# Retuning the ranks that order work inside each step of the layer-1 attention pipeline

A Trainium2 kernel in raw Bass, reviewed for correctness before it was run.

## The reference

~~~python
import numpy as np
import jax
import jax.numpy as jnp
def _softmax(x, axis=-1):
    return jax.nn.softmax(x, axis=axis)
def _gelu(x):
    return jax.nn.gelu(x, approximate=True)
def _silu(x):
    return jax.nn.silu(x)
def _sigmoid(x):
    return jax.nn.sigmoid(x)
def _layernorm(x, axis=-1, eps=1e-05):
    m = jnp.mean(x, axis=axis, keepdims=True)
    v = jnp.var(x, axis=axis, keepdims=True)
    return (x - m) / jnp.sqrt(v + eps)
def _scatter_add(tgt, idx, src, axis=0):
    return tgt.at[idx].add(src)
def _segment_sum(src, seg, n):
    return jax.ops.segment_sum(src, seg, n)
kernel_name = 'mk_seq_preln_d2_jaxref_r4_888953'
def setup_inputs(seed: int=0):
    np.random.seed(seed)
    _w = jnp.asarray
    def _L0_attn_setup():
        import jax, jax.numpy as jnp
        import numpy as np
        import math
        B, N, E, D = (4, 2048, 256, 64)
        key = jax.random.key(seed)
        kx, kq, kk, kv, ko = jax.random.split(key, 5)
        x = jax.random.normal(kx, (B, N, E), dtype=jnp.float32)
        wq = jnp.sign(jax.random.normal(kq, (D, E), dtype=jnp.float32)) / math.sqrt(E)
        wk = jnp.sign(jax.random.normal(kk, (D, E), dtype=jnp.float32)) / math.sqrt(E)
        wv = jnp.sign(jax.random.normal(kv, (D, E), dtype=jnp.float32)) / math.sqrt(E)
        wo = jnp.sign(jax.random.normal(ko, (E, D), dtype=jnp.float32)) / math.sqrt(D)
        return {'x': x, 'wq': wq, 'wk': wk, 'wv': wv, 'wo': wo}
    _L0_attn_in = _L0_attn_setup()
    def _L0_ffn_setup():
        import jax, jax.numpy as jnp
        import numpy as np
        HIDDEN = 256
        N_EXPERTS = 8
        TOP_K = 2
        INTER = 352
        N_SHARED = 2
        SCALE = 1.0
        key = jax.random.key(seed)
        ks = jax.random.split(key, 9)
        s_h = 1.0 / np.sqrt(HIDDEN)
        s_i = 1.0 / np.sqrt(INTER)
        x = jax.random.normal(ks[0], (2, 512, HIDDEN), dtype=jnp.float32)
        gate_w = jax.random.uniform(ks[1], (N_EXPERTS, HIDDEN), jnp.float32, -s_h, s_h)
        wg = jax.random.uniform(ks[2], (N_EXPERTS, HIDDEN, INTER), jnp.float32, -s_h, s_h)
        wu = jax.random.uniform(ks[3], (N_EXPERTS, HIDDEN, INTER), jnp.float32, -s_h, s_h)
        wd = jax.random.uniform(ks[4], (N_EXPERTS, INTER, HIDDEN), jnp.float32, -s_i, s_i)
        si = INTER * N_SHARED
        s_si = 1.0 / np.sqrt(si)
        swg = jax.random.uniform(ks[5], (HIDDEN, si), jnp.float32, -s_h, s_h)
        swu = jax.random.uniform(ks[6], (HIDDEN, si), jnp.float32, -s_h, s_h)
        swd = jax.random.uniform(ks[7], (si, HIDDEN), jnp.float32, -s_si, s_si)
        return {'x': x, 'gate_w': gate_w, 'wg': wg, 'wu': wu, 'wd': wd, 'swg': swg, 'swu': swu, 'swd': swd}
    _L0_ffn_in = _L0_ffn_setup()
    def _L1_attn_setup():
        import jax, jax.numpy as jnp
        import numpy as np
        EMB = 256
        HEADS = 16
        WINDOW = 128
        key = jax.random.key(seed)
        ks = jax.random.split(key, 9)
        B, N = (2, 512)
        s = 0.02
        f32 = jnp.float32
        return {'x': jax.random.normal(ks[0], (B, N, EMB), dtype=f32), 'Wq': jax.random.normal(ks[1], (EMB, EMB), dtype=f32) * s, 'bq': jnp.zeros((EMB,), dtype=f32), 'Wk': jax.random.normal(ks[2], (EMB, EMB), dtype=f32) * s, 'bk': jnp.zeros((EMB,), dtype=f32), 'Wv': jax.random.normal(ks[3], (EMB, EMB), dtype=f32) * s, 'bv': jnp.zeros((EMB,), dtype=f32), 'Wp': jax.random.normal(ks[4], (EMB, EMB), dtype=f32) * s, 'bp': jnp.zeros((EMB,), dtype=f32)}
    _L1_attn_in = _L1_attn_setup()
    def _L1_ffn_setup():
        import jax, jax.numpy as jnp
        import numpy as np
        D = 256
        H = 1024
        E = 8
        B, N = (2, 512)
        key = jax.random.key(seed)
        ks = jax.random.split(key, 5)
        x = jax.random.normal(ks[0], (B, N, D), dtype=jnp.float32)
        W1 = jax.random.normal(ks[1], (E, D, H), dtype=jnp.float32) / np.sqrt(D)
        W2 = jax.random.normal(ks[2], (E, H, D), dtype=jnp.float32) / np.sqrt(H)
        Wg = jax.random.normal(ks[3], (D, E), dtype=jnp.float32) / np.sqrt(D)
        bg = jax.random.normal(ks[4], (E,), dtype=jnp.float32) * 0.01
        return {'x': x, 'W1': W1, 'W2': W2, 'Wg': Wg, 'bg': bg}
    _L1_ffn_in = _L1_ffn_setup()
    _d = {'L0_attn_x': _L0_attn_in['x'], 'L0_attn_wq': _L0_attn_in['wq'], 'L0_attn_wk': _L0_attn_in['wk'], 'L0_attn_wv': _L0_attn_in['wv'], 'L0_attn_wo': _L0_attn_in['wo'], 'L0_ffn_gate_w': _L0_ffn_in['gate_w'], 'L0_ffn_wg': _L0_ffn_in['wg'], 'L0_ffn_wu': _L0_ffn_in['wu'], 'L0_ffn_wd': _L0_ffn_in['wd'], 'L0_ffn_swg': _L0_ffn_in['swg'], 'L0_ffn_swu': _L0_ffn_in['swu'], 'L0_ffn_swd': _L0_ffn_in['swd'], 'L1_attn_Wq': _L1_attn_in['Wq'], 'L1_attn_bq': _L1_attn_in['bq'], 'L1_attn_Wk': _L1_attn_in['Wk'], 'L1_attn_bk': _L1_attn_in['bk'], 'L1_attn_Wv': _L1_attn_in['Wv'], 'L1_attn_bv': _L1_attn_in['bv'], 'L1_attn_Wp': _L1_attn_in['Wp'], 'L1_attn_bp': _L1_attn_in['bp'], 'L1_ffn_W1': _L1_ffn_in['W1'], 'L1_ffn_W2': _L1_ffn_in['W2'], 'L1_ffn_Wg': _L1_ffn_in['Wg'], 'L1_ffn_bg': _L1_ffn_in['bg']}
    _x0 = _d['L0_attn_x']
    _d['L0_attn_x'] = jax.random.normal(jax.random.fold_in(jax.random.key(seed), 1), (8, 512, 256), dtype=_x0.dtype)
    del _x0
    return _d
def reference(L0_attn_x, L0_attn_wq, L0_attn_wk, L0_attn_wv, L0_attn_wo, L0_ffn_gate_w, L0_ffn_wg, L0_ffn_wu, L0_ffn_wd, L0_ffn_swg, L0_ffn_swu, L0_ffn_swd, L1_attn_Wq, L1_attn_bq, L1_attn_Wk, L1_attn_bk, L1_attn_Wv, L1_attn_bv, L1_attn_Wp, L1_attn_bp, L1_ffn_W1, L1_ffn_W2, L1_ffn_Wg, L1_ffn_bg):
    def _L0_attn_ref(x, wq, wk, wv, wo):
        import jax, jax.numpy as jnp
        import numpy as np
        import math
        B, N, E, D = (4, 2048, 256, 64)
        Q = jnp.einsum('bne,de->bnd', x, wq)
        K = jnp.einsum('bne,de->bnd', x, wk)
        V = jnp.einsum('bne,de->bnd', x, wv)
        energy = jnp.einsum('bnd,bne->bde', K, V)
        context = jnp.einsum('bnd,bde->bne', Q, energy)
        context = context * jnp.asarray(math.sqrt(3.0 / D), dtype=context.dtype)
        out = jnp.einsum('bnd,ed->bne', context, wo)
        return out
    def _L0_ffn_ref(x, gate_w, wg, wu, wd, swg, swu, swd):
        import jax, jax.numpy as jnp
        import numpy as np
        HIDDEN = 256
        N_EXPERTS = 8
        TOP_K = 2
        INTER = 352
        N_SHARED = 2
        SCALE = 1.0
        B, S, H = x.shape
        xf = x.reshape(-1, H)
        T = xf.shape[0]
        logits = xf.astype(jnp.float32) @ gate_w.astype(jnp.float32).T
        scores = jax.nn.softmax(logits, axis=-1)
        topw, topi = jax.lax.top_k(scores, TOP_K)
        denom = topw.sum(axis=-1, keepdims=True) + 1e-20
        topw = topw / denom * SCALE
        wdense = jnp.zeros((T, N_EXPERTS), jnp.float32).at[jnp.arange(T)[:, None], topi].set(topw)
        hg = jnp.einsum('th,ehi->eti', xf, wg)
        hu = jnp.einsum('th,ehi->eti', xf, wu)
        eo = jnp.einsum('eti,eih->eth', jax.nn.silu(hg) * hu, wd)
        y = jnp.einsum('te,eth->th', wdense, eo)
        shared = jax.nn.silu(xf @ swg) * (xf @ swu) @ swd
        return (y + shared).reshape(B, S, H)
    def _L1_attn_ref(x, Wq, bq, Wk, bk, Wv, bv, Wp, bp):
        import jax, jax.numpy as jnp
        import numpy as np
        EMB = 256
        HEADS = 16
        WINDOW = 128
        B, N, E = x.shape
        H = HEADS
        d = E // H
        def proj(W, b):
            y = jnp.einsum('bne,fe->bnf', x, W) + b
            return y.reshape(B, N, H, d).transpose(0, 2, 1, 3)
        q = proj(Wq, bq)
        k = proj(Wk, bk)
        v = proj(Wv, bv)
        energy = jnp.einsum('bhqd,bhkd->bhqk', q, k)
        idx = jnp.arange(N)
        out_of_window = jnp.abs(idx[:, None] - idx[None, :]) > WINDOW
        fmin = jnp.finfo(jnp.float32).min
        energy = jnp.where(out_of_window, fmin, energy)
        scaling = jnp.sqrt(jnp.float32(E))
        att = jax.nn.softmax(energy / scaling, axis=-1)
        out = jnp.einsum('bhqk,bhkd->bhqd', att, v)
        out = out.transpose(0, 2, 1, 3).reshape(B, N, E)
        return jnp.einsum('bne,fe->bnf', out, Wp) + bp
    def _L1_ffn_ref(x, W1, W2, Wg, bg):
        import jax, jax.numpy as jnp
        import numpy as np
        D = 256
        H = 1024
        E = 8
        B, N = (2, 512)
        b, n, d = x.shape
        e = Wg.shape[1]
        xf = x.reshape(b * n, d)
        logits = xf @ Wg + bg
        one_hot = jax.nn.one_hot(jnp.argmax(logits, axis=-1), e, dtype=x.dtype)
        h = jax.nn.gelu(jnp.einsum('td,edh->eth', xf, W1), approximate=True)
        y = jnp.einsum('eth,ehd->etd', h, W2)
        out = jnp.einsum('etd,te->td', y, one_hot)
        return out.reshape(b, n, d)
    x = L0_attn_x
    x = x + _L0_attn_ref(_layernorm(x, axis=-1), L0_attn_wq, L0_attn_wk, L0_attn_wv, L0_attn_wo)
    x = x + _L0_ffn_ref(_layernorm(x, axis=-1), L0_ffn_gate_w, L0_ffn_wg, L0_ffn_wu, L0_ffn_wd, L0_ffn_swg, L0_ffn_swu, L0_ffn_swd)
    x = x + _L1_attn_ref(_layernorm(x, axis=-1), L1_attn_Wq, L1_attn_bq, L1_attn_Wk, L1_attn_bk, L1_attn_Wv, L1_attn_bv, L1_attn_Wp, L1_attn_bp)
    x = x + _L1_ffn_ref(_layernorm(x, axis=-1), L1_ffn_W1, L1_ffn_W2, L1_ffn_Wg, L1_ffn_bg)
    return x
_drawn_inputs = setup_inputs
def setup_inputs(seed=0):
    import zlib
    import numpy as np
    out = dict(_drawn_inputs(seed))
    spreads = {'L1_attn_bq': (0.0, 2.0),
     'L1_attn_bk': (0.0, 2.0),
     'L1_attn_bv': (0.0, 0.8),
     'L1_attn_bp': (0.0, 2.0)}
    factors = {'L0_ffn_gate_w': 8.0,
     'L0_ffn_wg': 8.0,
     'L0_ffn_wu': 8.0,
     'L0_ffn_wd': 8.0,
     'L0_ffn_swg': 8.0,
     'L0_ffn_swu': 8.0,
     'L0_ffn_swd': 8.0,
     'L1_attn_Wq': 8.0,
     'L1_attn_Wk': 8.0,
     'L1_attn_Wv': 8.0,
     'L1_attn_Wp': 8.0,
     'L1_ffn_W1': 6.672,
     'L1_ffn_W2': 5.999,
     'L1_ffn_Wg': 6.311,
     'L1_ffn_bg': 8.0}
    for name, (base, spread) in spreads.items():
        noise = np.random.default_rng([zlib.crc32(name.encode()), seed]).standard_normal(out[name].shape)
        drawn = base * np.exp(spread * noise) if base else spread * noise
        out[name] = jnp.asarray(drawn.astype(out[name].dtype))
    for name, factor in factors.items():
        out[name] = (out[name] * factor).astype(out[name].dtype)
    return out
~~~

## The kernel before

This version passed the check below.

Parts that the change does not touch are left out, as marked.

~~~python
from contextlib import ExitStack
import concourse.bass as bass
from concourse import mybir
F32 = mybir.dt.float32
F32R = mybir.dt.float32r
BF16 = mybir.dt.bfloat16
I32 = mybir.dt.int32
ALU = mybir.AluOpType
ACT = mybir.ActivationFunctionType
AX = mybir.AxisListType
P = 128
B, N, E = 8, 512, 256
TPB = N // P
NT = B * TPB
EC = E // P
D0 = 64
NX = 8
TOP0, TOP1 = 2, 1
INTER = 352
SI = 704
HID = 1024
NBLK0 = NT * TOP0 + NX - 1
NBLK1 = NT * TOP1 + NX - 1
H, DH = 16, 16
G = 4
SLOT = 64
EPS = 1e-5
MASKED = -3.0e38
# ... lines 29 to 67 left out
def build(nc, a, out):
    ctx = ExitStack()
    with ctx:
        def sb(name, shape, dt=F32):
            return ctx.enter_context(nc.sbuf_tensor(name, shape, dt))
        def sem(name):
            return ctx.enter_context(nc.semaphore(name))
        def channel(name):
            return [sem(name), 0]
        X = sb("X", [P, NT, E])
        ARENA = 32768
# ... lines 79 to 115 left out
        normed = [nc.dram_tensor(f"normed{l}", [NT * P, E], F32, kind="Internal").ap() for l in range(2)]
        resid = nc.dram_tensor("resid", [NT * P, E], F32, kind="Internal").ap()
        results = nc.dram_tensor("results", [NBLK0 * P, E], F32, kind="Internal").ap()
        psum = ctx.enter_context(nc.psum_tensor("psum", [P, 8, 512], F32))
# ... lines 120 to 146 left out
        DC = 3
        IC = [P, P, INTER - 2 * P]
        wd0 = carve(arena, 11264, NX, DC, E)
        sgu = carve(arena, 17408, EC, 2, SI)
        SC = [P] * 5 + [SI - 5 * P]
# ... lines 152 to 500 left out
        def invert(l, ring, at, kept):
            top, nblk = (TOP0, TOP1)[l], (NBLK0, NBLK1)[l]
            CH = 4
# ... lines 504 to 569 left out
        NC = len(SC)
# ... lines 571 to 634 left out
        A_STEPS = [norm_stats, a_norm, a_turn, a_qkv, a_energy, a_fold, a_out, norm_stats, m_norm, m_turn, m_gate]
        PACE, LEAD = 3, 11
# ... lines 637 to 764 left out
        ROWS_S, ROWS_T = 3 * DH, 3 * DH + 2
        NG = H // G
# ... lines 767 to 779 left out
        O_BANK = banks([7])
# ... lines 781 to 867 left out
                k = act.mark(lambda e: e.activation(dst[:, p, :], psum[:, bk, :], ACT.Copy))
            else:
                k = dve.mark(lambda e: e.tensor_copy(dst[:, p, :], psum[:, bk, :]))
            s_banks.give(bk, k)
            return m, k
        def u_cols(u, of, i):
            b, g = divmod(u, NG)
            p = 2 * g + i
            qs = ct[b]["q"]
            pe.wait(*ct[b]["rows"])
            lane = act if of == "k" else dve
            lane.wait(*cols_readers.get(g, ()))
            if of == "k":
                m, k = rows_to_cols(lambda t: k_rows[:, t, p * P:(p + 1) * P], p, kT, lane)
                if p == H // 2 - 1:
                    k_ring.give(ct[b]["k"], m)
            else:
                m, k = rows_to_cols(lambda t: q_rows[:, qs, t, p * P:(p + 1) * P], p, qT, lane)
            un[u].setdefault("cols", []).append(k)
        cols_readers = {}
        def u_scores(u, i, hd):
            b, g = divmod(u, NG)
            lo, hi = window(i)
            w, off = hi - lo, i * P - lo
            pe.wait(*un[u]["cols"])
            p, r = 2 * g + hd // 2, SLOT * (hd % 2)
            bk = s_banks.take(pe)
            m = pe.mark(lambda e: e.matmul(
                psum[:, bk, 0:w], qT[r:r + ROWS_S, p, i * P:(i + 1) * P], kT[r:r + ROWS_S, p, lo:hi],
                start=True, stop=True))
            js = masked_ring.take(dve)
            dve.wait(m)
            k = dve.mark(lambda e: e.tensor_tensor_reduce(
                masked[:, js, 0:w], psum[:, bk, 0:w], mask[:, P - off:P - off + w], 1.0, MASKED,
                ALU.add, ALU.max, mx[:, b % 2, i, G * g + hd:G * g + hd + 1]))
            masked_ring.give(js, k)
            s_banks.give(bk, k)
            un[u]["mx"] = k
        def u_maxima(u):
            b, g = divmod(u, NG)
            qs = ct[b]["q"]
            m_in = mx[:, b % 2, :, G * g:G * g + G]
            rows_of = q_rowsv[:, qs, :, G * g:G * g + G, :]
            dve.wait(un[u]["mx"])
            k = dve.mark(lambda e: e.tensor_scalar(rows_of[:, :, :, ROWS_S], m_in, -1.0, None, ALU.mult))
            dve.wait(k)
            k = dve.mark(lambda e: e.scalar_tensor_tensor(
                rows_of[:, :, :, ROWS_S + 1], m_in, -1.0, rows_of[:, :, :, ROWS_S].bitcast(F32), ALU.mult, ALU.subtract))
            un[u]["maxima"] = k
        def u_cols_again(u, i):
            b, g = divmod(u, NG)
            p = 2 * g + i
            qs = ct[b]["q"]
            pe.wait(un[u]["maxima"])
            m, k = rows_to_cols(lambda t: q_rows[:, qs, t, p * P:(p + 1) * P], p, qT, act)
            if p == H // 2 - 1:
                q_ring.give(qs, m)
            un[u].setdefault("cols2", []).append(k)
        def u_exp(u, j, hd):
            b, g = divmod(u, NG)
            lo, hi = window(j)
            w = hi - lo
            if hd == 0:
                un[u]["pT", j] = pT_ring.take(act)
            s = un[u]["pT", j]
            pe.wait(*un[u]["cols2"])
            p, r = 2 * g + hd // 2, SLOT * (hd % 2)
            bk = s_banks.take(pe)
            m = pe.mark(lambda e: e.matmul(
                psum[:, bk, 0:w], kT[r:r + ROWS_T, p, j * P:(j + 1) * P], qT[r:r + ROWS_T, p, lo:hi],
                start=True, stop=True))
            act.wait(m)
            k = act.mark(lambda e: e.activation(
                pT[:, s, hd, 0:w], psum[:, bk, 0:w], ACT.Exp, scale=1.0 / E ** 0.5))
            s_banks.give(bk, k)
            if hd < G - 1:
                return
            if j == TPB - 1:
                cols_readers[g] = (m,)
            pool.wait(k)
            if j > 0:
                k = pool.mark(lambda e: e.affine_select(
                    out=pT[:, s, :, 0:P], in_=pT[:, s, :, 0:P], compare_op=ALU.is_ge, fill=0.0, base=0,
                    pattern=[[0, G], [1, P]], channel_multiplier=-1))
            if j < TPB - 1:
                k = pool.mark(lambda e: e.affine_select(
                    out=pT[:, s, :, w - P:w], in_=pT[:, s, :, w - P:w], compare_op=ALU.is_ge, fill=0.0, base=0,
                    pattern=[[0, G], [-1, P]], channel_multiplier=1))
            un[u]["pT", j] = s, k
        def u_values(u, j):
            b, g = divmod(u, NG)
            lo, hi = window(j)
            s, k = un[u]["pT", j]
            vs = ct[b]["v"]
            if j == 0:
                un[u]["o"] = O_BANK.take(pe)
            bk = un[u]["o"]
            pe.wait(k, ct[b]["k_v"])
            for hh in range(G):
                emit = lambda e, hh=hh: e.matmul(
                    psum[32 * hh:32 * hh + 32, bk, lo:hi], v32[:, vs, j, G * g + hh, :], pT[:, s, hh, 0:hi - lo],
                    start=(j == 0), stop=(j == TPB - 1), skip_group_check=True)
                m = pe.mark(emit) if hh == G - 1 else pe.do(emit)
            pT_ring.give(s, m)
            if j == TPB - 1:
                if g == NG - 1:
                    v_ring.give(vs, m)
                oT_ring.take(act)
                act.wait(m)
                k = act.mark(lambda e: e.activation(oT, psum[:, bk, :], ACT.Copy))
                O_BANK.give(bk, k)
                un[u]["oT"] = k
        def u_out(u):
            b, g = divmod(u, NG)
            pe.wait(un[u]["oT"])
            bk = s_banks.take(pe)
            for t in range(TPB):
                emit = lambda e, t=t: e.transpose(psum[:, bk, t * P:(t + 1) * P], oT[:, t * P:(t + 1) * P], ident[:, :])
                m = pe.mark(emit) if t == TPB - 1 else pe.do(emit)
            oT_ring.give(0, m)
            if g == 0:
                o_ring.take(dve)
            v = psum[:, bk, :].rearrange("p (t h f) -> p t h f", t=TPB, h=G)
            rec_ring.take(dve)
            dve.wait(m)
            k = dve.mark(lambda e: e.reciprocal(rec, v[:, :, :, DH]))
            dve.wait(k)
            k = dve.mark(lambda e: e.tensor_tensor(
                o[:, :, G * DH * g:G * DH * (g + 1)].rearrange("p t (h d) -> p t h d", h=G), v[:, :, :, 0:DH],
                rec.rearrange("p t (h i) -> p t h i", i=1).broadcast_to([P, TPB, G, DH]), ALU.mult))
            s_banks.give(bk, k)
            rec_ring.give(0, k)
            ct[b]["o"] = k
        def c_project(b, c):
            pe.wait(ct[b]["o"])
            if c == 0:
                oT2_ring.take(act)
            bk = s_banks.take(pe)
            for t in range(TPB):
                emit = lambda e, t=t: e.transpose(
                    psum[:, bk, t * P:(t + 1) * P], o[:, t, c * P:(c + 1) * P], ident[:, :])
                m = pe.mark(emit) if t == TPB - 1 else pe.do(emit)
            act.wait(m)
            k = act.mark(lambda e: e.activation(oT2[:, c, :], psum[:, bk, :], ACT.Copy))
            s_banks.give(bk, k)
            if c == EC - 1:
                o_ring.give(0, m)
            ct[b]["oT2"] = k
        def c_residual(b, half):
            pe.wait(ct[b]["oT2"])
            bk = s_banks.take(pe)
            for t in (2 * half, 2 * half + 1):
                for c in range(EC):
                    emit = lambda e, t=t, c=c: e.matmul(
                        psum[:, bk, (t % 2) * E:(t % 2 + 1) * E], oT2[:, c, t * P:(t + 1) * P], w_p[:, c, :],
                        start=(c == 0), stop=(c == EC - 1))
                    m = pe.mark(emit) if t % 2 and c else pe.do(emit)
            t0 = b * TPB + 2 * half
            dve.wait(m, k_resid[t0])
            k = dve.mark(lambda e: e.tensor_tensor(
                X[:, t0:t0 + 2, :].rearrange("p t c -> p (t c)"), X[:, t0:t0 + 2, :].rearrange("p t c -> p (t c)"),
                psum[:, bk, :], ALU.add))
            s_banks.give(bk, k)
            k_resid[t0] = k_resid[t0 + 1] = k
            if half == 0:
                return
            oT2_ring.give(0, m)
            ct[b]["projected"] = (m,)
            sp.wait(k)
            ct[b]["stored"] = sp.dma(c_resid, lambda e: e.dma_start(
                resid.rearrange("(b t p) c -> p b t c", p=P, t=TPB)[:, b, :, :], X[:, b * TPB:(b + 1) * TPB, :]))
        def d_norm(b, *tiles):
            c_norm(b, *tiles)
            if tiles[-1] == TPB - 1:
                s, k = ct[b]["xn"]
                ct[b]["xn4"] = s, k, keep_normed(1, b, s, k)
        def d_turn(b):
            s, k, ct[b]["kept"] = ct[b]["xn4"]
            xs = xnT_ring.take(act)
            dve.wait(*xnT_ring.readers.get(xs, ()))
            ct[b]["xnT4"] = xs, transpose_batch(s, k, xnT[:, xs, :, :], s_banks, xn_ring, ct[b]["kept"])
        def d_gate(b):
            xs, ks = ct[b]["xnT4"]
            m, ct[b]["gate"] = gate(1, b, xnT[:, xs, :, :], ks, s_banks)
            xnT_ring.give(xs, m)
        k_w = {}
        def load_expert(x):
            sp.wait(*arena_free(x))
            sp.dma(c_w1[x], lambda e: e.dma_start(w1[:, x, :, :], a["w1"][x].rearrange("(c p) n -> p c n", p=P)))
            k_w[x] = sp.dma(c_w1[x], lambda e: e.dma_start(w2[:, x, :, :], a["w2"][x].rearrange("(c p) n -> p c n", p=P)))
        def arena_free(x):
            if x < 2:
                return q_ring.readers[x]
            if x == 2:
                return k_ring.readers[0]
            if x in (3, 4):
                return cols_readers[NG - 1]
            return v_ring.readers[0] + v_ring.readers[1] + (ct[B - 1]["projected"] if x == NX - 1 else ())
        NU = B * NG
        cc = {}
        LOW = -2
        R_COLS, R_EXP, R_VAL, R_AGAIN, D_AGAIN, R_OUT, R_PROJ, D_PROJ, R_QKV = 0.7, 0.5, 2.8, 1.9, 1, 2.7, 1.7, 1, 2.6
        PRE = 4 * NG
        for b in range(B):
            s0 = (b - 1) * PRE - 1
            for i in range(TPB * TOP0):
                t, j = b * TPB + i // TOP0, i % TOP0
                at(cc, s0 - 1 + i, 9, fetch, t, j)
                at(cc, s0 + i, 8, add_fetched, t, j)
                if j == TOP0 - 1:
                    at(cc, s0 + i, 8.5, tile_stats, t)
            at(cc, s0 + 7, 9, norm_scale, b)
            at(cc, s0 + 8, 7, c_norm, b, 0, 1)
            at(cc, s0 + 9, 7, c_norm, b, 2, 3)
            at(cc, s0 + 10, 1.6, c_turn, b)
            for t in range(TPB):
                at(cc, s0 + 11 + t, R_QKV, c_qkv, b, t)
                at(cc, s0 + 12 + t, LOW, c_low, b, t)
        for u in range(NU):
            b, g = divmod(u, NG)
            for n, (of, i) in enumerate((("k", 0), ("k", 1), ("q", 0), ("q", 1))):
                at(cc, 4 * u - 2, n + R_COLS, u_cols, u, of, i)
            for i in range(TPB):
                for hd in range(G):
                    at(cc, 4 * u + i, hd, u_scores, u, i, hd)
                    at(cc, 4 * (u + 1) + i + 1, hd + R_EXP, u_exp, u, i, hd)
                at(cc, 4 * (u + 1) + i + 3, R_VAL, u_values, u, i)
            at(cc, 4 * (u + 1), -1, u_maxima, u)
            for i in range(2):
                at(cc, 4 * (u + 1), R_AGAIN + i * D_AGAIN, u_cols_again, u, i)
            at(cc, 4 * (u + 1) + 7, R_OUT, u_out, u)
            if g == NG - 1:
                s1 = 4 * (u + 1) + 8
                for c in range(EC):
                    at(cc, s1, R_PROJ + D_PROJ * c, c_project, b, c)
                for half in range(TPB // 2):
                    at(cc, s1 + 1, R_PROJ + D_PROJ * half, c_residual, b, half)
                for t in range(TPB):
                    at(cc, s1 + 1 + t // 2, 8, tile_stats, b * TPB + t)
                at(cc, s1 + 2, 9, norm_scale, b)
                at(cc, s1 + 3, 7, d_norm, b, 0, 1)
                at(cc, s1 + 4, 7, d_norm, b, 2, 3)
                at(cc, s1 + 5, 1.6, d_turn, b)
                at(cc, s1 + 5, 9, d_gate, b)
        end = 4 * NU
        at(cc, end - 4, 10, load_expert, 2)
        at(cc, end - 12, 10, load_expert, (B - 2) % 2)
        at(cc, end + 1, 10, load_expert, (B - 1) % 2)
        for x in (3, 4):
            at(cc, end + 5, 10, load_expert, x)
        for x in (5, 6, 7):
            at(cc, end + 10, 10, load_expert, x)
        run(cc)
        for _ in find_rows(1, ct[B - 1]["gate"], s_banks, 4096, 0, [ct[b]["kept"] for b in (B - 2, B - 1)]):
            pass
        k_expert1, k_token1 = found["expert", 1], found["token", 1]
        def experts1():
            h = carve(work, 0, 2, HID)
            hT = carve(work, 2048, 2, HID)
            xs = carve(work, 4096, 3, E)
            xsT = carve(work, 4864, 2, E)
            xr = carve(work, 5376, 4, E)
            y = carve(work, 6400, 3, E)
            rx, rt, rh, ra, rr, ry = (Ring(list(range(n))) for n in (3, 2, 2, 2, 4, 3))
            x_banks, u_banks, t_banks, o_banks = banks([6]), banks([(0, 1), (2, 3)]), banks([(4, 5)]), banks([7])
            it = [dict() for _ in range(NBLK1)]
            k_done = {}
            kept = [k_token1, k_expert1, ct[B - 1]["stored"]] + [ct[b]["kept"] for b in (B - 2, B - 1)]
            HC = HID // P
            def load(b):
                it[b]["xs"] = load_rows(1, b, rx, xs, kept)
            def load_residual(b):
                s = rr.take(pool)
                it[b]["xr"] = s, pool.dma(c_xrow[s], lambda e: e.indirect_dma_start(
                    out=xr[:, s, :], out_offset=None, in_=resid,
                    in_offset=bass.IndirectOffsetOnAxis(ap=token_of[:, 1, b:b + 1], axis=0)))
            def turn(b):
                it[b]["xsT"] = turn_rows(*it[b]["xs"], xs, xsT, x_banks, rt, rx)
            def up(b):
                q, k = it[b]["xsT"]
                pe.wait(k, k_w[min(b, NX - 1)], k_expert1)
                pair = u_banks.take(pe)
                def emit_up(e):
                    x = e.value_load(blk_expert[0:1, 1, b:b + 1], min_val=0, max_val=NX - 1)
                    for u in range(2):
                        for c in range(EC):
                            m = e.matmul(psum[:, pair[u], :], xsT[:, q, c * P:(c + 1) * P],
                                         w1[:, bass.ds(x, 1), c, u * N:(u + 1) * N],
                                         start=(c == 0), stop=(c == EC - 1))
                    return m
                m = pe.mark(emit_up)
                rt.give(q, m)
                s = rh.take(act)
                act.wait(m)
                k = act.mark(lambda e: e.activation(
                    h[:, s, :], psum[:, pair[0]:pair[0] + 2, :].rearrange("p a n -> p (a n)"), ACT.Gelu_apprx_tanh))
                u_banks.give(pair, k)
                it[b]["h"] = s, k
            def turn_h(b):
                s, k = it[b]["h"]
                pe.wait(k)
                pair = t_banks.take(pe)
                for c in range(HC):
                    emit = lambda e, c=c: e.transpose(psum[:, pair[c // 4], (c % 4) * P:(c % 4 + 1) * P],
                                                      h[:, s, c * P:(c + 1) * P], ident[:, :])
                    m = pe.mark(emit) if c % 4 == 3 else pe.do(emit)
                    if c == 3:
                        m0 = m
                rh.give(s, m)
                q = ra.take(dve)
                dve.wait(m0)
                kd = dve.mark(lambda e: e.tensor_copy(hT[:, q, 0:N], psum[:, pair[0], :]))
                dve.wait(m)
                kd = dve.mark(lambda e: e.tensor_copy(hT[:, q, N:2 * N], psum[:, pair[1], :]))
                t_banks.give(pair, kd)
                it[b]["hT"] = q, kd
            def down(b):
                q, k = it[b]["hT"]
                pe.wait(k)
                bk = o_banks.take(pe)
                def emit_down(e):
                    x = e.value_load(blk_expert[0:1, 1, b:b + 1], min_val=0, max_val=NX - 1)
                    for c in range(HC):
                        m = e.matmul(psum[:, bk, 0:E], hT[:, q, c * P:(c + 1) * P], w2[:, bass.ds(x, 1), c, :],
                                     start=(c == 0), stop=(c == HC - 1))
                    return m
                m = pe.mark(emit_down)
                ra.give(q, m)
                r, k = it[b]["xr"]
                s = ry.take(dve)
                dve.wait(m, k)
                k = dve.mark(lambda e: e.tensor_tensor(y[:, s, :], psum[:, bk, 0:E], xr[:, r, :], ALU.add))
                o_banks.give(bk, k)
                rr.give(r, k)
                pool.wait(k)
                k_done[s] = pool.dma(c_out[s], lambda e: e.indirect_dma_start(
                    out=out.rearrange("b n c -> (b n) c"),
                    out_offset=bass.IndirectOffsetOnAxis(ap=token_out[:, b:b + 1], axis=0),
                    in_=y[:, s, :], in_offset=None, bounds_check=NT * P - 1, oob_is_err=False))
                ry.give(s, k_done[s])
            pipeline(NBLK1, [load, lambda b: None, lambda b: (turn(b), load_residual(b)), up, turn_h, down])
            return list(k_done.values())
        sp.wait(*experts1())
        @block.tensor
        def _(e):
            for f in pe.todo:
                f(e)
        @block.scalar
        def _(e):
            for f in act.todo:
                f(e)
        @block.vector
        def _(e):
            for f in dve.todo:
                f(e)
        @block.gpsimd
        def _(e):
            for f in pool.todo:
                f(e)
        @block.sync
        def _(e):
            for f in sp.todo:
                f(e)
def kernel(**inputs):
    import numpy as np
    import concourse.bacc as bacc
    from concourse.bass_utils import run_bass_kernel_spmd
    g = {k: np.asarray(v) for k, v in inputs.items()}
    arrays = {
        "x": g["L0_attn_x"],
        "wkvT": np.concatenate([g["L0_attn_wk"], g["L0_attn_wv"]]).T,
        "wqT": g["L0_attn_wq"].T,
        "woT": g["L0_attn_wo"].T,
        "gate0T": g["L0_ffn_gate_w"].T,
        "wg": g["L0_ffn_wg"], "wu": g["L0_ffn_wu"], "wd": g["L0_ffn_wd"],
        "swg": g["L0_ffn_swg"], "swu": g["L0_ffn_swu"], "swd": g["L0_ffn_swd"],
        "wqkvT": np.concatenate([g["L1_attn_Wq"], g["L1_attn_Wk"], g["L1_attn_Wv"]]).T,
        "bqkv": np.concatenate([g["L1_attn_bq"], g["L1_attn_bk"], g["L1_attn_bv"]]),
        "wpT": g["L1_attn_Wp"].T, "bp": g["L1_attn_bp"],
        "w1": g["L1_ffn_W1"], "w2": g["L1_ffn_W2"], "gate1": g["L1_ffn_Wg"], "bg": g["L1_ffn_bg"],
    }
    arrays = {f"in_{k}": np.ascontiguousarray(v) for k, v in arrays.items()}
    nc = bacc.Bacc("TRN2", target_bir_lowering=False, num_devices=1)
    aps = {k[3:]: nc.dram_tensor(k, v.shape, mybir.dt.from_np(v.dtype), kind="ExternalInput").ap()
           for k, v in arrays.items()}
    out = nc.dram_tensor("out", arrays["in_x"].shape, F32, kind="ExternalOutput").ap()
    build(nc, aps, out)
    return run_bass_kernel_spmd(nc, [arrays], core_ids=[0]).results[0]["out"]
~~~

## The change

The layer-1 attention is emitted as a list of steps, and within a step the pieces run in order of a rank. The change moves `c_low`, the preparation of the low parts of the next batch's rows, behind the maxima pass. It moves the attention-times-values matmuls `u_values` earlier in the step, between the second and third score groups. The arithmetic, buffers and step numbers stay as they were; the aim is better overlap of the engines.

~~~diff
--- before.py
+++ after.py
@@ -1064,10 +1064,10 @@
                 return cols_readers[NG - 1]
             return v_ring.readers[0] + v_ring.readers[1] + (ct[B - 1]["projected"] if x == NX - 1 else ())
         NU = B * NG
         cc = {}
-        LOW = -2
-        R_COLS, R_EXP, R_VAL, R_AGAIN, D_AGAIN, R_OUT, R_PROJ, D_PROJ, R_QKV = 0.7, 0.5, 2.8, 1.9, 1, 2.7, 1.7, 1, 2.6
+        LOW = -0.5
+        R_COLS, R_EXP, R_VAL, R_AGAIN, D_AGAIN, R_OUT, R_PROJ, D_PROJ, R_QKV = 0.7, 0.5, 1.8, 1.9, 1, 2.7, 1.7, 1, 2.6
         PRE = 4 * NG
         for b in range(B):
             s0 = (b - 1) * PRE - 1
             for i in range(TPB * TOP0):
~~~

## The check

The check is the build for the chip, then a run in the instruction-level simulator with its race detector on. The run must end, and the outputs must be finite and agree with the reference within bounds. The ways it can end:

A. it passes
B. a data race: two accesses to the same memory (SBUF, PSUM or DRAM) that nothing orders, a PSUM bank conflict among them
C. a semaphore race: a wait that different increments can meet, or an increment or clear that is not ordered with a wait and can change what the wait sees
D. deadlock or hang: instructions wait on each other for ever, whether the build finds the cycle, the simulator stops, or the run times out
E. NaN or inf turns up in an output or on the way
F. wrong values: finite, but they differ from the reference by more than the check allows
G. a read of memory that was never written or still holds another tile's data, or an access out of bounds
H. the build refuses the kernel: no space, an operand or instruction that the hardware rules do not allow, or a check of the builder such as low-precision accumulation
I. the chip stops the program with an error

## The review, before the run

Only two ranks move: `LOW` from -2 to -0.5 and `R_VAL` from 2.8 to 1.8. Every `at(cc, …)` call is visible, so the swapped pairs can be listed. The bodies of `at`, `run`, `Ring`, `c_qkv` and `c_low` are not shown.

**Deadlock.** Each wait takes a mark or DMA value already produced when the wait is emitted. Emission order is therefore a valid completion order, whatever the ranks. What remains is a consumer emitted before its producer (a build error) or a hazard that the old order covered by accident.

**`c_low`.**
- `c_low(b,t)` sits at step `s0 + 12 + t` = 16b-5+t. Its producer `c_qkv(b,t)` is one step earlier.
- Its first consumer, `u_cols(4b)`, is at step 16b-2 with rank 0.7. There `c_low(b,3)` has rank -0.5, so `ct[b]["rows"]` is still complete first.
- The only rank between -2 and -0.5 is `u_maxima` at -1, in steps that are multiples of 4. The one swap is `c_low(b,1)` with `u_maxima(4b-2)` at step 16b-4.
- `u_maxima` writes the q slot of batch b-1, while `c_low` prepares batch b. `q_ring` has two slots, as `arena_free` shows.
- `u_maxima` has its own `dve.wait(un[u]["mx"])`. The last batch runs it with no `c_low` in the same step, so it does not lean on waits issued there.
- No bank is taken at those ranks, so even a bank held from `c_qkv` into `c_low` sees the same sequence.
- `k_ring`: the k rows of batch b-1 are released at step 16b-6, rank 1.7. `c_qkv(b,0)` follows at 2.6, unchanged.

**`u_values`.** At step 4(u+1)+j+3 it now precedes `u_cols_again` i=0 (1.9), `u_scores` hd=2 (2), `u_exp` hd=2 (2.5), `c_qkv` (2.6), and four pieces at 2.7: `u_out`, the first q `u_cols`, `c_project` c=1 and `c_residual` half=1.
- pT: `u_exp(u,j)` ends two steps earlier. `pe.wait(k, ct[b]["k_v"])` waits for the last pool select, which itself waited for the last exp.
- pT slots: a take at rank 0.5 still comes before the release two steps later, now at 1.8. Three slots stay live, as before.
- v: the last read of batch b-2 is at step 16b-10, and `c_qkv(b,0)` is at 16b-6. The order is unchanged.
- s_banks: `u_values` takes none, so their rotation does not change.

**The place that deserves the least trust** is step 4(u+2)+3, where `u_values(u+1,0)` now precedes `u_out(u)`. Formerly `u_out` made PE wait on `un[u]["oT"]`, the ACT copy that drains bank 7, before PE overwrote that bank. That accidental cover is gone.

The explicit one remains. `O_BANK.give(bk, k)` records the same ACT mark, and `un[u]["o"] = O_BANK.take(pe)` makes PE wait for it. The PSUM page of the Trainium skill says PE and ACT on one bank and quadrant collide, so this wait matters.

`u_values(u+1,0)` does not touch `oT`. The next `oT` write is at 4(u+2)+6, after `oT_ring.give(0, m)` at 4(u+2)+3, and `oT_ring.take(act)` waits for it.

**Tail.** With `end` = 128, the last `u_exp` is at 132 and the last `u_values` at 134. `u_out(31)` is at 135 and the last `c_residual` at 137. Experts 3 and 4 load at 133 and experts 5 to 7 at 138. The reader records used by `arena_free` all exist by then, and their last writers do not change. `cols_readers[3]` comes from step 132 at rank 3.5, after `u_values` under either rank.

**Numerics and memory.** The same instructions run on the same operands. Accumulation over j in bank 7 keeps its order, with `start=(j == 0)` first in each quadrant. Semaphore totals are unchanged, and no shape or address moves. The new ranks tie with no other rank in their steps.

Chances: A 94%, B 2.5%, C 0.5%, D 1%, E 0.3%, F 0.7%, G 0.5%, H 0.4%, I 0.1%.

Forecast: A

## The result

The version passed the check.

## An earlier try

An earlier version of this change failed with a data race:

~~~text
RaceCondition: Single-core race (core 0)
WRITE(k_rows_50) without proper synchronization with prior op READ(k_rows_50) which is PE instruction #1674, but this WRITE is only synchronized with PE instructions through #1668.
Prior Instruction I-6577 :  PE Matmult out=[dt.float32@psum_set+1920:[[4096, 128], [1, 128]]] in=[dt.float32@ident_set:[[128, 128], [1, 128]], dt.float32@k_rows_50_set+3072:[[4096, 128], [1, 128]]] start_tensor_calc=True stop_tensor_calc=True is_transpose=True tile_size=(128, 128) tile_position=(0, 0)  update:S[s_pe]++1
Current Instruction I-16033 : ACT Activation out=[dt.float32r@k_rows_50_set+3072:[[4096, 128], [64, 16], [1, 32]]] in=[dt.float32@work_set+4864:[[8192, 128], [16, 16], [0, 2], [1, 16]], 0, 1, 0] func=ActivationFunctionType.Copy  update:S[s_act]++1
~~~

From that version to this one:

~~~diff
--- before.py
+++ after.py
@@ -1059,19 +1059,19 @@
             if x < 2:
                 return q_ring.readers[x]
             if x == 2:
                 return k_ring.readers[0]
             if x in (3, 4):
                 return cols_readers[NG - 1]
             return v_ring.readers[0] + v_ring.readers[1] + (ct[B - 1]["projected"] if x == NX - 1 else ())
         NU = B * NG
         cc = {}
-        LOW = 1.2
+        LOW = -0.5
         R_COLS, R_EXP, R_VAL, R_AGAIN, D_AGAIN, R_OUT, R_PROJ, D_PROJ, R_QKV = 0.7, 0.5, 1.8, 1.9, 1, 2.7, 1.7, 1, 2.6
         PRE = 4 * NG
         for b in range(B):
             s0 = (b - 1) * PRE - 1
             for i in range(TPB * TOP0):
                 t, j = b * TPB + i // TOP0, i % TOP0
                 at(cc, s0 - 1 + i, 9, fetch, t, j)
                 at(cc, s0 + i, 8, add_fetched, t, j)
                 if j == TOP0 - 1:
~~~

## Why

The passing run and the failed try differ only in `LOW`; both have `R_VAL` at 1.8. So the failure belongs to where `c_low` ran, and moving it to -0.5 cured it.

**`c_low` before the transposes of k.** `c_low(b,t)` is placed at step `s0 + 12 + t`, with `s0 = (b - 1) * PRE - 1` and `PRE = 16`, which gives 16b-5+t. Tile 3 falls at 16b-2. The first reader, `u_cols` of unit 4b with `"k", 0`, falls at 4u-2, also 16b-2, with rank 0 + `R_COLS` = 0.7.

Only the rank orders these two pieces. At -0.5, `c_low(b,3)` is emitted first, and `pe.wait(*ct[b]["rows"])` then covers all four tiles. At 1.2 the transpose was emitted first, and the write to the same rows came after it.

The report fits that transpose and a write of tile 3:
- A row of `k_rows` has 4096 elements, four tiles of 1024 (`H` = 16 slots of `SLOT` = 64). Offset 3072 is therefore tile 3, column 0: p = 0, so g = 0 and i = 0.
- The PSUM offset 1920 is 3·512 + 384: bank 3, column block t = 3.
- The write covers 32 columns of each of 16 slots of tile 3. Slots 0 and 1 lie inside the 128 columns being read.

No other pair of `c_low` and `u_cols` was out of order. Tiles 0 to 2 fall in earlier steps, and the remaining `u_cols` pieces of the step rank at 1.7, 2.7 and 3.7, behind 1.2.

The report complains that the write did not wait for the read. A wait added for that alone could have silenced this message but would have left the transpose reading tile 3 before its write. The cure had to be the order.

The slip needed is small: any `LOW` above 0.7 puts the pieces the wrong way round.

**`c_low` past `u_maxima`.** The one piece passed between -2 and -0.5 is `u_maxima` at -1, in step 16b-4. It writes the `q_rowsv` slot of batch b-1 and carries its own `dve.wait(un[u]["mx"])`. The pass agrees that nothing leaned on the old order.

**Bank 7.** `u_values(u+1,0)` is at step 4(u+2)+3, rank 1.8, and `u_out(u)` is in the same step at 2.7. PE no longer passes `pe.wait(un[u]["oT"])` before it starts the bank again. The explicit wait on that copy that remains is `O_BANK.give(bk, k)`, which hands over the ACT mark, and `un[u]["o"] = O_BANK.take(pe)`. Had the bank been given back with the matmul's mark instead, that wait would not have covered the ACT copy.

**The `pT` ring.** `u_exp(u,j)` takes a slot at rank 0.5, and `u_values(u,j)` gives it back two steps later, now at 1.8. The take at 0.5 of that later step still comes first, so three slots stay live, as before.

**Not settled.** The body of `c_low` is left out. Which piece issued the reported ACT write does not follow from `LOW` being the only difference. How `ct[b]["rows"]` is filled is also left out; the earlier try got past `pe.wait(*ct[b]["rows"])`, so the name existed, but what it held did not cover the late write of tile 3. The batch of the reported instructions is not pinned. Each rank changed alone was not run, and no timing is shown.

## On a chip

The simulator pass leaves open whether PE's start on bank 7 and ACT's copy out of it ever meet on silicon; the Trainium skill's PSUM page says two engines on one bank and quadrant at the same time raise a collision error and can corrupt data. By the code, the ACT mark recorded in `O_BANK.give(bk, k)` keeps them apart, though the body of the ring is left out. No run on a chip is shown.

## The review in hindsight

The forecast was right, and the deciding step was this: "Its first consumer, `u_cols(4b)`, is at step 16b-2 with rank 0.7. There `c_low(b,3)` has rank -0.5, so `ct[b]["rows"]` is still complete first." That is exactly the pair the earlier try had the wrong way round.

One real flaw stands in the deadlock paragraph: "a consumer emitted before its producer (a build error)". The earlier try was such a case, and it was built and failed in the race detector instead. `pe.wait(*ct[b]["rows"])` unpacks a collection, so it can pass with an entry missing or stale. The starred wait hints at this. The forecast did not depend on it, because the order itself had been checked.

The place named as least trusted, bank 7, held. The narrower margin was the step that `c_low(b,3)` and the first `u_cols` share, where one rank alone decides.

## What to carry to other kernels

When work is emitted in order of step and rank, list every producer and consumer that share a step and compare their ranks as numbers; here 1.2 against 0.7 was a race and -0.5 passed. Do not count on a consumer emitted too early to stop the build: a wait on a collection filled piece by piece can cover only some of the pieces. When a race report names a late write after a read, ask whether the read should have come second before adding a wait. When a piece moves ahead of another, check which waits it used to inherit and whether it still has one of its own.
